# Moving the expert phase's start-up work (bias scaling, first weight copy, Sigmoid table load, TensorE warm-up) into the end of the two routing phases

A Trainium2 kernel in raw Bass, reviewed for correctness before it was run.

## The reference

~~~python
import numpy as np
import jax
import jax.numpy as jnp
def _softmax(x, axis=-1):
    return jax.nn.softmax(x, axis=axis)
def _gelu(x):
    return jax.nn.gelu(x, approximate=True)
def _silu(x):
    return jax.nn.silu(x)
def _sigmoid(x):
    return jax.nn.sigmoid(x)
def _layernorm(x, axis=-1, eps=1e-05):
    m = jnp.mean(x, axis=axis, keepdims=True)
    v = jnp.var(x, axis=axis, keepdims=True)
    return (x - m) / jnp.sqrt(v + eps)
def _scatter_add(tgt, idx, src, axis=0):
    return tgt.at[idx].add(src)
def _segment_sum(src, seg, n):
    return jax.ops.segment_sum(src, seg, n)
kernel_name = 'mk_macaron_d1_jaxref_r8_068b1b'
def setup_inputs(seed: int=0):
    np.random.seed(seed)
    _w = jnp.asarray
    def _L0_attn_setup():
        import jax, jax.numpy as jnp
        import numpy as np
        HEADS = 16
        PHI = (1.0 + np.sqrt(5.0)) / 2.0
        def phi_bias(L):
            pos = jnp.arange(L, dtype=jnp.float32) * PHI % 1.0
            dist = jnp.abs(pos[:, None] - pos[None, :])
            return jnp.log(jnp.exp(-dist) + 1e-08)
        key = jax.random.key(seed)
        k1, k2, k3, k4 = jax.random.split(key, 4)
        B, L, D = (2, 256, 128)
        x = jax.random.normal(k1, (B, L, D), dtype=jnp.float32)
        w_qkv = jax.random.normal(k2, (D, 3 * D), dtype=jnp.float32) * D ** (-0.5)
        w_proj = jax.random.normal(k3, (D, D), dtype=jnp.float32) * D ** (-0.5)
        b_proj = jax.random.normal(k4, (D,), dtype=jnp.float32) * 0.01
        return {'x': x, 'w_qkv': w_qkv, 'w_proj': w_proj, 'b_proj': b_proj}
    _L0_attn_in = _L0_attn_setup()
    def _L0_ffn_setup():
        import jax, jax.numpy as jnp
        import numpy as np
        DIM = 128
        HIDDEN = 512
        E = 8
        B, S = (2, 512)
        key = jax.random.key(seed)
        ks = jax.random.split(key, 8)
        sd = 1.0 / np.sqrt(DIM)
        sh = 1.0 / np.sqrt(HIDDEN)
        return {'x': jax.random.normal(ks[0], (B, S, DIM), dtype=jnp.float32), 'router_w': jax.random.uniform(ks[1], (DIM, E), jnp.float32, -sd, sd), 'router_b': jax.random.uniform(ks[2], (E,), jnp.float32, -sd, sd), 'w1': jax.random.uniform(ks[3], (E, DIM, 2 * HIDDEN), jnp.float32, -sd, sd), 'b1': jax.random.uniform(ks[4], (E, 2 * HIDDEN), jnp.float32, -sd, sd), 'w2': jax.random.uniform(ks[5], (E, HIDDEN, DIM), jnp.float32, -sh, sh), 'b2': jax.random.uniform(ks[6], (E, DIM), jnp.float32, -sh, sh)}
    _L0_ffn_in = _L0_ffn_setup()
    _d = {'L0_attn_x': _L0_attn_in['x'], 'L0_attn_w_qkv': _L0_attn_in['w_qkv'], 'L0_attn_w_proj': _L0_attn_in['w_proj'], 'L0_attn_b_proj': _L0_attn_in['b_proj'], 'L0_ffn_router_w': _L0_ffn_in['router_w'], 'L0_ffn_router_b': _L0_ffn_in['router_b'], 'L0_ffn_w1': _L0_ffn_in['w1'], 'L0_ffn_b1': _L0_ffn_in['b1'], 'L0_ffn_w2': _L0_ffn_in['w2'], 'L0_ffn_b2': _L0_ffn_in['b2']}
    _x0 = _d['L0_attn_x']
    _d['L0_attn_x'] = jax.random.normal(jax.random.fold_in(jax.random.key(seed), 1), (4, 1024, 128), dtype=_x0.dtype)
    del _x0
    return _d
def reference(L0_attn_x, L0_attn_w_qkv, L0_attn_w_proj, L0_attn_b_proj, L0_ffn_router_w, L0_ffn_router_b, L0_ffn_w1, L0_ffn_b1, L0_ffn_w2, L0_ffn_b2):
    def _L0_attn_ref(x, w_qkv, w_proj, b_proj):
        import jax, jax.numpy as jnp
        import numpy as np
        HEADS = 16
        PHI = (1.0 + np.sqrt(5.0)) / 2.0
        def phi_bias(L):
            pos = jnp.arange(L, dtype=jnp.float32) * PHI % 1.0
            dist = jnp.abs(pos[:, None] - pos[None, :])
            return jnp.log(jnp.exp(-dist) + 1e-08)
        B, L, D = x.shape
        H = HEADS
        Dh = D // H
        scale = Dh ** (-0.5)
        qkv = (x @ w_qkv).reshape(B, L, 3, H, Dh)
        q = jnp.transpose(qkv[:, :, 0], (0, 2, 1, 3))
        k = jnp.transpose(qkv[:, :, 1], (0, 2, 1, 3))
        v = jnp.transpose(qkv[:, :, 2], (0, 2, 1, 3))
        attn = jnp.einsum('bhid,bhjd->bhij', q, k) * scale
        attn = attn + phi_bias(L)[None, None]
        attn = jax.nn.softmax(attn, axis=-1)
        out = jnp.einsum('bhij,bhjd->bhid', attn, v)
        out = jnp.transpose(out, (0, 2, 1, 3)).reshape(B, L, D)
        return out @ w_proj + b_proj
    def _L0_ffn_ref(x, router_w, router_b, w1, b1, w2, b2):
        import jax, jax.numpy as jnp
        import numpy as np
        DIM = 128
        HIDDEN = 512
        E = 8
        B, S = (2, 512)
        logits = jnp.einsum('bsd,de->bse', x, router_w) + router_b
        probs = jax.nn.softmax(logits, axis=-1)
        top1 = jnp.argmax(probs, axis=-1)
        out = jnp.zeros_like(x)
        for i in range(E):
            h = jnp.einsum('bsd,df->bsf', x, w1[i]) + b1[i]
            a, g = jnp.split(h, 2, axis=-1)
            y = jnp.einsum('bsh,hd->bsd', a * jax.nn.sigmoid(g), w2[i]) + b2[i]
            out = out + jnp.where((top1 == i)[..., None], y, 0.0)
        return out
    x = L0_attn_x
    x = x + 0.5 * _L0_ffn_ref(_layernorm(x, axis=-1), L0_ffn_router_w, L0_ffn_router_b, L0_ffn_w1, L0_ffn_b1, L0_ffn_w2, L0_ffn_b2)
    x = x + _L0_attn_ref(_layernorm(x, axis=-1), L0_attn_w_qkv, L0_attn_w_proj, L0_attn_b_proj)
    x = x + 0.5 * _L0_ffn_ref(_layernorm(x, axis=-1), L0_ffn_router_w, L0_ffn_router_b, L0_ffn_w1, L0_ffn_b1, L0_ffn_w2, L0_ffn_b2)
    return x
_drawn_inputs = setup_inputs
def setup_inputs(seed=0):
    import zlib
    import numpy as np
    out = dict(_drawn_inputs(seed))
    spreads = {}
    factors = {'L0_attn_b_proj': 3.85, 'L0_ffn_b1': 3.219}
    for name, (base, spread) in spreads.items():
        noise = np.random.default_rng([zlib.crc32(name.encode()), seed]).standard_normal(out[name].shape)
        drawn = base * np.exp(spread * noise) if base else spread * noise
        out[name] = jnp.asarray(drawn.astype(out[name].dtype))
    for name, factor in factors.items():
        out[name] = (out[name] * factor).astype(out[name].dtype)
    return out
~~~

## The kernel before

This version passed the check below.

Parts that the change does not touch are left out, as marked.

~~~python
from contextlib import ExitStack
import concourse.bass as bass
from concourse import mybir
P = 128
D = 128
B, L = 4, 1024
NTOK = B * L
NT = NTOK // P
HEADS, DH = 16, 8
NHEAD = B * HEADS
E, HID = 8, 512
ET = NT + E - 1
REGION = NTOK + P
SPARE = E - 1
ROW = 2 * D + 1
W1 = 2 * HID + 2 * HID // P
KT = L // P
HALF = 512
QUART = 256
VW = DH + 1
COMBO = 9 * DH
BIAS0, BIASN = COMBO, 6 * KT
MAX0 = BIAS0 + BIASN
TROWS = MAX0 + 2
SLOTS = 5
PARTS = "mhl", "hml"
STORES = 4
SROWS = 4 * DH
DIMSTEP = HEADS * 2 * L
SLOTSTEP = DH * DIMSTEP
BATCHSTEP = SLOTS * SLOTSTEP
PBLK = L
AHEAD = 5
LEAD = 2
XBUF = 4
NBUF = 4
LN_EPS = 1e-5
ALU = mybir.AluOpType
ACT = mybir.ActivationFunctionType
AX = mybir.AxisListType
F32 = mybir.dt.float32
BF16 = mybir.dt.bfloat16
I32 = mybir.dt.int32
C_ID, C_TRI, C_ONE, C_IOTA, C_BASE, C_CARRY, C_TOK, C_TILE = 0, 128, 256, 384, 392, 400, 440, 472
C_BASES = C_TILE + ET
C_PART = C_BASES + E
C_DIAG = C_PART + 1
C_END = C_DIAG + KT * P
class Mem:
    def __init__(self, nc, ctx):
        self.nc, self.ctx = nc, ctx
    def sb(self, name, shape, dt=F32):
        return self.ctx.enter_context(self.nc.sbuf_tensor(name, shape, dt))
    def ps(self, name, shape, dt=F32):
        return self.ctx.enter_context(self.nc.psum_tensor(name, shape, dt))
    def sem(self, name):
        return self.ctx.enter_context(self.nc.semaphore(name))
def scatter_group(nc, pool, d, g, n):
    row = ROW
    for t in range(4 * n, 4 * n + 4):
        pool.indirect_dma_start(
            out=d.sorted[g.turn], out_offset=bass.IndirectOffsetOnAxis(ap=g.pos[:, t:t + 1], axis=0),
            in_=g.rows[:, t * row:(t + 1) * row], in_offset=None).then_inc(g.s_put, 16)
def load_rows(sp, d, g, tag, n, row):
    sp.dma_start(g.xs[:, n, :], d.sorted[tag][bass.ds(row, P), :]).then_inc(g.s_xs[n], 16)
def tile_row_of(sp, g, i):
    return sp.value_load(g.trow[0:1, bass.ds(i, 1)], min_val=0, max_val=E * REGION + (SPARE - 1) * P)
def load_first_rows(sp, d, g, tag):
    sp.wait_ge(g.s_plan, 1)
    rows = [tile_row_of(sp, g, n) for n in range(XBUF - 1)]
    sp.wait_ge(g.s_spare[tag], 16)
    sp.wait_ge(g.s_put, 16 * NT)
    for n, row in enumerate(rows):
        load_rows(sp, d, g, tag, n, row)
# ... lines 75 to 89 left out
def plan_tiles(nc, dve, g, p):
# ... lines 91 to 113 left out
    nc.vector.tensor_reduce(p.eidf[:], p.before[:], AX.X, ALU.add)
    nc.vector.tensor_tensor(p.below[:], p.before[:], p.gap[:].unsqueeze(1).to_broadcast([P, ET, E]), ALU.mult)
    dve.drain()
    nc.vector.tensor_scalar(g.eid[:], p.eidf[0:1, :], float(E - 1), None, ALU.min)
    nc.vector.tensor_tensor(p.before[:], p.before[:], p.step[:].unsqueeze(1).to_broadcast([P, ET, E]),
                            ALU.mult)
    nc.vector.tensor_reduce(p.limit[:], p.below[:], AX.X, ALU.add)
    dve.drain()
    nc.vector.tensor_reduce(p.rows[:], p.before[:], AX.X, ALU.add)
    nc.vector.tensor_scalar(p.limit[:], p.limit[:], p.top[:, 0:1], None, ALU.add)
    dve.drain()
    nc.vector.tensor_tensor(p.rows[:], p.rows[:], tile_row, ALU.add)
    dve.drain()
    nc.vector.tensor_tensor(g.trow[:], p.rows[0:1, :], p.limit[0:1, :], ALU.min).then_inc(g.s_plan, 1)
    nc.vector.tensor_tensor(g.twice[:], p.rows[:], p.limit[:], ALU.subtract)
    dve.drain()
    nc.vector.tensor_scalar(g.twice[:], g.twice[:], g.const[:, C_PART:C_PART + 1], float(NTOK), ALU.is_gt,
                            ALU.mult)
def phase_first(nc, d, g):
    groups = NT // 4
    with ExitStack() as ctx:
        m = Mem(nc, ctx)
        def sem(name):
            return m.sem(f"s_{name}_first")
        def sb(name, shape, dt=F32):
            return m.sb(f"{name}_first", shape, dt)
        def banks(name):
            return [m.ps(f"{name}{s}_first", [P, HALF]) for s in range(2)]
        stats, mv = sb("stats", [P, 2, 4, 6]), sb("mv", [P, 2, 4, 2])
        var, std, rstd = (sb(n, [P, 2, 4]) for n in ("var", "std", "rstd"))
        xT = sb("xT", [P, 2, HALF])
        psT = banks("psT")
        s_var, s_std, s_xn, s_tp, s_xT, s_used = (
            sem(n) for n in ("var", "std", "xn", "tp", "xT", "used"))
        xn, xt = g.xn, g.xt
        s_src = [sem(f"src{n}") for n in range(groups)]
        psL = banks("psL")
        logit, eq, row = (sb(n, [P, 2, 4, E]) for n in ("logit", "eq", "row"))
        hot, upto = sb("hot", [P, 2, E, 5]), sb("upto", [P, 2, E, 5])
        best, pick, posf = (sb(n, [P, 2, 4]) for n in ("best", "pick", "posf"))
        s_upto, s_rank, s_read, s_pos = sem("upto"), sem("rank"), sem("read"), sem("pos")
        plan = Plan(m, "first", psL[groups % 2])
        s_small = sem("small")
        block = ctx.enter_context(nc.Block(no_gpsimd_drain=True))
        def cols(n):
            return slice(n * HALF, (n + 1) * HALF)
        def live(n):
            return 0 <= n < groups
        @block.sync
        def _(sp):
            for n in range(groups):
                sp.dma_start(xt[:, 4 * n:4 * n + 4, :], d.x[:, cols(n)].rearrange("p (j d) -> p j d", d=D))\
                    .then_inc(s_src[n], 16)
                if n == 0:
                    sp.dma_start(g.const[:, 0:C_DIAG], d.const[:, 0:C_DIAG]).then_inc(s_small, 16)
                    sp.dma_start(g.wr[:], d.router_w).then_inc(s_small, 16)
# ... lines 170 to 172 left out
            fill_spare(sp, d, "a", g.s_spare["a"])
            sp.dma_start(g.w1, d.w1).then_inc(g.s_w, 16)
            sp.dma_start(g.w2, d.w2).then_inc(g.s_w, 16)
            sp.dma_start(g.b2, d.b2.partition_broadcast(P)).then_inc(g.s_w, 16)
            sp.dma_start(g.const[:, C_DIAG:], d.const[:, C_DIAG:]).then_inc(g.s_later, 16)
            sp.dma_start(g.wqkv[:], d.w_qkv).then_inc(g.s_later, 16)
# ... lines 179 to 183 left out
        def _(pool):
# ... lines 185 to 188 left out
            pool.wait_ge(g.s_spare["a"], 16)
            pool.wait_ge(g.s_put, 16 * NT)
        @block.vector
        def _(dve):
# ... lines 193 to 200 left out
            for t in range(-2, groups + 1):
# ... lines 202 to 215 left out
                if place:
                    dve.wait_ge(s_rank, t)
                    nc.vector.tensor_tensor(row[:, o], hot[:, o, :, 1:5].rearrange("p e j -> p j e"),
                                            psL[o][:, 4 * E:8 * E].rearrange("p (j e) -> p j e", e=E),
                                            ALU.mult).then_inc(s_read, 1)
                dve.drain()
                if choose:
# ... lines 223 to 242 left out
                if live(fresh):
                    nc.vector.tensor_scalar(var[:, s, :], mv[:, s, :, 1], LN_EPS, None, ALU.add)\
                        .then_inc(s_var, 1)
                if choose:
# ... lines 247 to 250 left out
                    nc.vector.tensor_copy(hot[:, s, :, 0], upto[:, o, :, 4] if t else
                                          g.const[:, C_BASE:C_BASE + E])
                    dve.drain()
                    nc.vector.tensor_tensor_scan(
                        upto[:, s].rearrange("p e j -> p (e j)"), g.const[:, C_CARRY:C_CARRY + 5 * E],
                        hot[:, s].rearrange("p e j -> p (e j)"), 0.0, ALU.mult, ALU.add)\
                        .then_inc(s_upto, 1)
                if live(fresh):
                    dve.wait_ge(s_std, fresh + 1)
                    nc.vector.reciprocal(rstd[:, s, :], std[:, s, :])
                    dve.drain()
            plan_tiles(nc, dve, g, plan)
        @block.tensor
        def _(pe):
            pe.wait_ge(s_small, 3 * 16)
            def turn(n):
                s = n % 2
                pe.wait_ge(s_xn, n + 1)
                if n >= 2:
                    pe.wait_ge(s_xT, n - 1)
                for j in range(4):
                    last = nc.tensor.transpose(psT[s][:, j * D:(j + 1) * D], xn[:, 4 * n + j, 0:D], g.ident)
                last.then_inc(s_tp, 1)
            def use(n):
                s = n % 2
# ... lines 276 to 278 left out
                for j in range(4):
                    last = nc.tensor.matmul(psL[s][:, j * E:(j + 1) * E], xT[:, s, j * D:(j + 1) * D],
                                            g.wr[:], start=True, stop=True)
                last.then_inc(s_used, 1)
            def rank(n):
# ... lines 284 to 286 left out
                nc.tensor.matmul(out, g.const[:, C_TRI:C_TRI + P],
                                 hot[:, s, :, 1:5].rearrange("p e j -> p j e"), start=True, stop=False)
                nc.tensor.matmul(out, g.const[:, C_ONE:C_ONE + P],
                                 upto[:, s, :, 0:4].rearrange("p e j -> p j e"), start=False,
                                 stop=True).then_inc(s_rank, 1)
                if n == groups - 1:
                    nc.tensor.matmul(psL[1 - s][:, 0:E], g.const[:, C_ONE:C_ONE + P], upto[:, s, :, 4],
                                     start=True, stop=True).then_inc(plan.s_cnt, 1)
            for t in range(-2, groups):
                if live(t + 1):
                    turn(t + 1)
                    use(t + 1)
                if live(t):
                    rank(t)
        @block.scalar
        def _(act):
            for t in range(-2, groups + 1):
                n, s = t + 1, (t + 1) % 2
                if live(n):
                    act.wait_ge(s_tp, n + 1)
                    if n >= 2:
                        act.wait_ge(s_used, n - 1)
                    nc.scalar.copy(xT[:, s, :], psT[s][:]).then_inc(s_xT, 1)
                n, s = t + 2, t % 2
                if live(n):
                    act.wait_ge(s_var, n + 1)
                    nc.scalar.activation(std[:, s, :], var[:, s, :], ACT.Sqrt).then_inc(s_std, 1)
def phase_attend(nc, d, g):
    groups = NT // 4
    with ExitStack() as ctx:
        m = Mem(nc, ctx)
        def banks(name):
            return [m.ps(f"{name}{s}_attend", [P, HALF]) for s in range(2)]
        stats, mv = m.sb("stats_attend", [P, 2, 4, 6]), m.sb("mv_attend", [P, 2, 4, 2])
        var, std, rstd = (m.sb(f"{n}_attend", [P, 2, 4]) for n in ("var", "std", "rstd"))
        xn, xT = m.sb("xn_attend", [P, 2, HALF]), m.sb("xT_attend", [P, 2, HALF])
        g.part = part = g.big[:, 2 * KT * PBLK - groups * 2 * 3 * HALF // 2:].bitcast(BF16)\
            .rearrange("p (n z a c) -> p n z a c", n=groups, z=2, a=3)
        minus = m.sb("minus", [P, P], BF16)
        psT, psV = m.ps("psT_attend", [P, HALF]), m.ps("psV_attend", [P, HALF])
        psM = m.ps("psM_attend", [P, 2, HALF])
        ORDER = [0, 4, 1, 5, 2]
# ... lines 329 to 334 left out
        s_s, s_max = g.s_s, g.s_max
        block = ctx.enter_context(nc.Block(no_gpsimd_drain=True))
        x = g.xt
        def cols(n):
# ... lines 339 to 369 left out
        def _(dve):
            nc.vector.tensor_scalar(minus[:], g.ident, -1.0, None, ALU.mult).then_inc(s_prep, 1)
            nc.vector.tensor_scalar(g.wqkv[:, 0:D], g.wqkv[:, 0:D], float(DH) ** -0.5, None, ALU.mult)\
                .then_inc(s_prep, 1)
            def maximum(n):
                dve.wait_ge(s_s, n + 1)
                nc.vector.tensor_reduce(g.nmax[0][:, ORDER[n]:ORDER[n] + 1], psM[:], AX.XY, ALU.max,
                                        negate=True).then_inc(s_max, 1)
            for t in range(-2, groups):
                n, s = t + 1, (t + 1) % 2
# ... lines 380 to 418 left out
        def _(pe):
            pe.wait_ge(s_prep, 2)
            def project(n, z):
# ... lines 422 to 426 left out
                nc.tensor.matmul(psQ[z][s][:], g.wqkv[:, z * D:(z + 1) * D], xT[:, s, :],
                                 start=True, stop=True).then_inc(s_qk, 1)
            def score(n):
                qt, u = ORDER[n], 2 * (n % 2)
# ... lines 431 to 480 left out
        def _(act):
            for t in range(-2, groups):
                n, s = t + 1, (t + 1) % 2
                if live(n):
                    act.wait_ge(s_tp, n + 1)
                    if n >= 2:
                        act.wait_ge(s_vp, n - 1)
                    nc.scalar.copy(xT[:, s, :], psT[:]).then_inc(s_xT, 1)
                if live(t):
                    for z in range(2):
# ... lines 491 to 501 left out
                if live(n):
                    for z in range(2):
                        act.wait_ge(s_qk, 2 * n + z + 1)
                        nc.scalar.copy(piece(n, z, "h"), psQ[z][s][:]).then_inc(s_hi, 1)
def phase_experts(nc, d, g, tag):
    to = d.results[tag]
    with ExitStack() as ctx:
        m = Mem(nc, ctx)
        xs, s_xs = g.xs, g.s_xs
        xb = m.sb(f"xb{tag}", [P, XBUF, D])
        ids = m.sb(f"ids{tag}", [P, XBUF], I32)
        xsT = m.sb(f"xsT{tag}", [P, 2, P])
        w1s = m.sb(f"w1s{tag}", [P, 2, W1])
        sig = m.sb(f"sig{tag}", [P, 2, HID])
        hid = m.sb(f"hid{tag}", [P, 2, HID])
        y = m.sb(f"y{tag}", [P, 2, D])
        warm = m.sb(f"warm{tag}", [1, 1])
        psA = [m.ps(f"psA{tag}{s}", [P, HID]) for s in range(2)]
        psG = [m.ps(f"psG{tag}{s}", [P, HID]) for s in range(2)]
        psY = [m.ps(f"psY{tag}{s}", [P, 512]) for s in range(2)]
        psX = m.ps(f"psX{tag}", [P, 512])
        S = {n: m.sem(f"s_{n}{tag}") for n in
             ("xt", "xsT", "w1s", "h", "sig", "hid", "id", "yp", "y", "go")}
        s_st = [m.sem(f"s_st{tag}{s}") for s in range(2)]
        block = ctx.enter_context(nc.Block(no_gpsimd_drain=True))
        T = ET
        LOOPS = (T - 7) // XBUF
        AFTER = XBUF + XBUF * LOOPS
        def steps(eng, step):
            for i in range(1 - XBUF, XBUF):
                step(i, i, i, 0)
            with eng.Fori(0, LOOPS) as q:
                for r in range(XBUF, 2 * XBUF):
                    step(q * XBUF + r, r, None, q)
            for i in range(AFTER, T + 1):
                step(i, i, i, 0)
        def live(at, lag):
            return at is None or 0 <= at - lag < T
        def later(at, lag, n):
            return at is None or at - lag >= n
        @block.sync
# ... lines 543 to 551 left out
        def _(pool):
            def step(i, r, at, q):
                if live(at, 1):
# ... lines 555 to 557 left out
                    pool.indirect_dma_start(
                        out=to, in_=y[:, s, :], in_offset=None,
                        bounds_check=NTOK - 1, oob_is_err=False,
                        out_offset=bass.IndirectOffsetOnAxis(
                            ap=ids[:, (r + 3) % XBUF:(r + 3) % XBUF + 1], axis=0)).then_inc(s_st[s], 16)
            steps(pool, step)
            for s in range(2):
                pool.wait_ge(s_st[s], 16 * ((T + 1 - s) // 2))
        @block.tensor
        def _(pe):
            pe.wait_ge(g.s_w, 48)
            def step(i, r, at, q):
                s = r % 2
                if live(at, 0):
                    pe.wait_ge(S["xsT"], i + 1)
                    pe.wait_ge(S["w1s"], i + 1)
                    for a, (ps, used) in enumerate(((psG[s], "sig"), (psA[s], "hid"))):
                        if later(at, 0, 2):
                            pe.wait_ge(S[used], i - 1)
                        for c in range(4):
                            lo = (1 - a) * HID + c * P
                            last = nc.tensor.matmul(ps[:, c * P:(c + 1) * P], w1s[:, s, lo:lo + P],
                                                    xsT[:, s, :], start=True, stop=True)
                        last.then_inc(S["h"], 1)
                if live(at, -1):
                    pe.wait_ge(s_xs[(r + 1) % XBUF], 16 * (q + (r + 1) // XBUF + 1))
                    if later(at, -1, 1):
                        pe.wait_ge(S["xsT"], i + 1)
                    nc.tensor.transpose(psX[:, 0:P], xs[:, (r + 1) % XBUF, 0:D], g.ident)\
                        .then_inc(S["xt"], 1)
                if live(at, 1):
                    e = pe.value_load(g.eid[0:1, bass.ds(i - 1, 1)], min_val=0, max_val=E - 1)
                    pe.wait_ge(S["hid"], i)
                    if later(at, 1, 2):
                        pe.wait_ge(S["y"], i - 2)
                    for c in range(4):
                        last = nc.tensor.matmul(psY[1 - s][:, 0:D], hid[:, 1 - s, c * P:(c + 1) * P],
                                                g.w2[:, bass.ds(e * HID + c * P, P)],
                                                start=(c == 0), stop=(c == 3))
                    last.then_inc(S["yp"], 1)
            steps(pe, step)
        @block.vector
        def _(dve):
            dve.wait_ge(g.s_w, 48)
            nc.vector.tensor_scalar(g.b2, g.b2, 0.5, None, ALU.mult)
            dve.drain()
            def expert(i):
                return dve.value_load(g.eid[0:1, bass.ds(i, 1)], min_val=0, max_val=E - 1)
            def step(i, r, at, q):
                s = r % 2
                if live(at, -1):
                    e = expert(i + 1)
                    if later(at, -1, 2):
                        dve.wait_ge(S["h"], 2 * i)
                        dve.wait_ge(S["hid"], i)
                    nc.vector.tensor_copy(w1s[:, 1 - s, :], g.w1[:, bass.ds(e * W1, W1)])\
                        .then_inc(S["w1s"], 1)
                    dve.wait_ge(s_xs[(r + 1) % XBUF], 16 * (q + (r + 1) // XBUF + 1))
                    if later(at, -1, XBUF):
                        dve.wait_ge(s_st[1 - s], 16 * (2 * q + (r - 3) // 2 + 1))
                    nc.vector.tensor_tensor(xb[:, (r + 1) % XBUF, :], g.b2[:, bass.ds(e * D, D)],
                                            xs[:, (r + 1) % XBUF, D + 1:], ALU.add)
                    nc.vector.tensor_tensor(ids[:, (r + 1) % XBUF:(r + 1) % XBUF + 1],
                                            xs[:, (r + 1) % XBUF, D:D + 1],
                                            g.twice[:, bass.ds(i + 1, 1)], ALU.max).then_inc(S["id"], 1)
                if live(at, 1):
                    more = xb[:, (r + 3) % XBUF, :]
                    dve.drain()
                    dve.wait_ge(S["yp"], i)
                    if later(at, 1, 2):
                        dve.wait_ge(s_st[1 - s], 16 * (2 * q + (r - 3) // 2 + 1))
                    last = nc.vector.scalar_tensor_tensor(
                        out=y[:, 1 - s, :], in0=psY[1 - s][:, 0:D], scalar=0.5, in1=more,
                        op0=ALU.mult, op1=ALU.add)
                    last.then_inc(S["y"], 1)
                if live(at, 0):
                    if later(at, 0, 2):
                        dve.wait_ge(S["yp"], i - 1)
                    for c in range(4):
                        if c == 0:
                            dve.wait_ge(S["h"], 2 * i + 2)
                            dve.wait_ge(S["sig"], i + 1)
                        last = nc.vector.scalar_tensor_tensor(
                            out=hid[:, s, c * P:(c + 1) * P], in0=psA[s][:, c * P:(c + 1) * P],
                            scalar=w1s[:, s, 2 * HID + c:2 * HID + c + 1],
                            in1=sig[:, s, c * P:(c + 1) * P], op0=ALU.add, op1=ALU.mult)
                    last.then_inc(S["hid"], 1)
            steps(dve, step)
        @block.scalar
        def _(act):
            nc.scalar.activation(warm[:], g.const[0:1, 0:1], ACT.Sigmoid)
            def step(i, r, at, q):
                s = r % 2
                if live(at, 0):
                    act.wait_ge(S["h"], 2 * i + 1)
                    if later(at, 0, 2):
                        act.wait_ge(S["hid"], i - 1)
                    for c in range(4):
                        b = 2 * HID + 4 + c
                        last = nc.scalar.activation(sig[:, s, c * P:(c + 1) * P],
                                                    psG[s][:, c * P:(c + 1) * P], ACT.Sigmoid,
                                                    bias=w1s[:, s, b:b + 1])
                    last.then_inc(S["sig"], 1)
                if live(at, -1):
                    act.wait_ge(S["xt"], i + 2)
                    if later(at, -1, 2):
                        act.wait_ge(S["h"], 2 * i)
                    nc.scalar.copy(xsT[:, 1 - s, :], psX[:, 0:P]).then_inc(S["xsT"], 1)
# ... lines 666 to 702 left out
def phase_attention_last(nc, d, g):
    with ExitStack() as ctx:
# ... lines 705 to 748 left out
        N = NHEAD
        ORDER = [0, 4, 1, 5, 2, 6, 3, 7]
        TURN = 16 * NBUF
        BANK = [n % 3 for n in range(TURN - 1)] + [1]
        BANK_AGE = [min(a for a in range(1, TURN) if BANK[n - a] == BANK[n]) for n in range(TURN)]
# ... lines 754 to 761 left out
        def live(at, head):
            return at is None or 0 <= at + head < N
        def later(at, head, n):
            return at is None or at + head >= n
        def filled(q, r, head):
# ... lines 767 to 772 left out
        def _(sp):
# ... lines 774 to 831 left out
            load_num(sp, d, g, 3)
            sp.dma_start(g.w1, d.w1).then_inc(g.s_w, 16)
            sp.dma_start(g.w2, d.w2).then_inc(g.s_w, 16)
            sp.dma_start(g.b2, d.b2.partition_broadcast(P)).then_inc(g.s_w, 16)
            load_first_rows(sp, d, g, "b")
        @block.tensor
        def _(pe):
# ... lines 839 to 929 left out
            def rank(n):
# ... lines 931 to 935 left out
                nc.tensor.matmul(out, g.const[:, C_ONE:C_ONE + P],
                                 upto[:, s, :, 0:4].rearrange("p e j -> p j e"), start=False,
                                 stop=True).then_inc(s_rank, 1)
                if n == groups - 1:
                    nc.tensor.matmul(psL[1 - s][:, 0:E], g.const[:, C_ONE:C_ONE + P], upto[:, s, :, 4],
                                     start=True, stop=True).then_inc(plan.s_cnt, 1)
            def between(at, p):
                if (at, p) == (N - 2, 0):
# ... lines 944 to 954 left out
            def spread(n):
# ... lines 956 to 960 left out
                for j in range(4):
                    k = 4 * s + j
                    last = nc.tensor.matmul(psD[s][:, j * P:(j + 1) * P], pickhead[:, k * P:(k + 1) * P],
                                            g.rec[:, (B - 1) % 2, :], start=True, stop=True)
                last.then_inc(s_spread, 1)
            steps(pe, step, -2, N + 1)
            for t in range(0, groups):
                if is_group(t + 1) and t + 1 >= LEAD:
                    turn(t + 1)
                if t == 3:
                    spread(groups - 2)
                    spread(groups - 1)
                if is_group(t + 3):
                    project(t + 3)
                if is_group(t + 1):
                    use(t + 1)
                rank(t)
        @block.vector
        def _(dve):
            nc.vector.memset(psV[:], 0.0).then_inc(s_one, 1)
            for s in range(2):
                nc.vector.memset(vst[s][:, :, DH:VW], 1.0).then_inc(s_one, 1)
            for s in range(2):
                nc.vector.memset(mpart[s][:, 2:4, :], 0.0).then_inc(s_one, 1)
            def step(i, r, at, q):
                for n in range(KT):
                    if at == N - 4 and n in (3, 5):
                        reciprocals(n // 2 - 1)
                    if at == N - 3 and n == 5:
                        reciprocals(2)
                    if n == 2 and live(at, 1):
                        dve.wait_ge(s_mp, i + 2)
                        if later(at, 1, 2):
                            dve.wait_ge(s_mr[(r + 3) % NBUF], 64 * filled(q, r, -1))
                        nc.vector.transpose(mrow[(r + 1) % 2][:],
                                            mpart[(r + 1) % 2][:].rearrange("p a t -> p (a t)"))\
                            .then_inc(s_mt, 1)
                    if live(at, 2) and (at != -2 or n >= AHEAD):
# ... lines 999 to 1002 left out
                        nc.vector.tensor_reduce(nmax[r % 2][:, qt:qt + 1], psS[n % 2][:], AX.XY, ALU.max,
                                                negate=True).then_inc(s_max, 1)
            def reciprocals(b):
                dve.wait_ge(g.s_den_in[b], 16)
# ... lines 1007 to 1009 left out
            def divide_last(n):
# ... lines 1011 to 1014 left out
                nc.vector.tensor_tensor(aT[:, n % 2, :], g.num[:, (B - 1) % 2, n % 2 * HALF:(n % 2 + 1) * HALF],
                                        psD[n % 2][:], ALU.mult).then_inc(s_aT_last, 1)
            def new_x(n):
                dve.wait_ge(s_o, n + 1)
# ... lines 1019 to 1045 left out
            for t in range(-2, groups + 1):
# ... lines 1047 to 1071 left out
                if place:
                    dve.wait_ge(s_rank, t)
                    nc.vector.tensor_tensor(row[:, o], hot[:, o, :, 1:5].rearrange("p e j -> p j e"),
                                            psL[o][:, 4 * E:8 * E].rearrange("p (j e) -> p j e", e=E),
                                            ALU.mult).then_inc(s_read, 1)
                dve.drain()
                if place:
# ... lines 1079 to 1090 left out
                if choose:
# ... lines 1092 to 1098 left out
                    nc.vector.tensor_tensor_scan(
                        upto[:, s].rearrange("p e j -> p (e j)"), g.const[:, C_CARRY:C_CARRY + 5 * E],
                        hot[:, s].rearrange("p e j -> p (e j)"), 0.0, ALU.mult, ALU.add)\
                        .then_inc(s_upto, 1)
                if ahead == groups - 3:
                    reciprocals(B - 1)
                if is_group(fresh) and fresh < LEAD:
                    dve.drain()
                    inverse_root(s)
                elif is_group(fresh):
                    dve.wait_ge(s_std, fresh + 1 - LEAD)
                    nc.vector.reciprocal(rstd[:, s, :], std[:, s, :])
                    dve.drain()
                    nc.vector.scalar_tensor_tensor(out=less[:, s, :], in0=mv[:, s, :, 0], scalar=-1.0,
                                                   in1=rstd[:, s, :], op0=ALU.mult, op1=ALU.mult)\
                        .then_inc(s_rs, 1)
            plan_tiles(nc, dve, g, plan)
        @block.scalar
        def _(act):
            def step(i, r, at, q):
                for n in range(16):
                    if live(at, 0):
                        act.wait_ge(s_t, 16 * i + n + 1)
                        if n == 0 and later(at, 0, 2):
                            act.wait_ge(s_pv, i - 1)
                        if n == 0 and at in (0, 1):
                            for b in (2 * at, 2 * at + 1):
                                act.wait_ge(g.s_out[b], 32 * STORES)
                        kt, half = n // 2, n % 2
                        lo = kt * PBLK + half * HALF
                        nc.scalar.activation(prob[r % 2][:, lo:lo + HALF], psE[BANK[16 * (r % NBUF) + n]][:],
                                             ACT.Exp).then_inc(s_exp, 1)
                    if n == 0 and r % 2 == 1 and live(at, -2):
                        act.wait_ge(s_pv, i - 1)
                        s = (r - 3) // 2 % 2
                        if later(at, -3, 4):
                            act.wait_ge(s_os[s], 32 * (q + (r - 3) // 4))
                        nc.scalar.copy(osum[s][:], psV[:]).then_inc(s_ev, 1)
                    if at is not None and n % 4 == 3:
                        between(at, n // 4)
            def turned(n):
                s = n % 2
                act.wait_ge(s_tp, n + 1)
                if n >= 2:
                    act.wait_ge(s_used, n - 1)
                nc.scalar.copy(xT[:, s, :], psT).then_inc(s_xT, 1)
            def between(at, p):
                if (at, p) == (N - 1, 1):
                    turned(0)
                if (at, p) == (N, 3):
                    turned(1)
                    nc.scalar.activation(warm[:], g.const[0:1, 0:1], ACT.Sqrt)
            def normalise(n):
                s = n % 2
# ... lines 1153 to 1155 left out
                                                bias=less[:, s, j:j + 1], scale=rstd[:, s, j:j + 1])
                last.then_inc(s_xn, 1)
            for n in (6, 7):
                for z in range(2):
                    store_parts(act, d, g, n, z)
            nc.scalar.activation(warm[:], g.const[0:1, 0:1], ACT.Exp)
            steps(act, step, -1, 66)
            for n in range(LEAD, groups):
                act.wait_ge(s_var, n + 1)
                nc.scalar.activation(std[:, n % 2, :], var[:, n % 2, :], ACT.Sqrt).then_inc(s_std, 1)
                normalise(n)
                turned(n)
        @block.gpsimd
        def _(pool):
            pool.wait_ge(s_one, 5)
            nc.gpsimd.memset(none[:], 0.0)
            pool.drain()
            diag = g.const[:, C_DIAG:C_DIAG + KT * P].rearrange("p (k q) -> p k q", q=P)
            def step(i, r, at, q):
                if live(at, 1):
                    mp, nm = mpart[(r + 1) % 2], nmax[(r + 1) % 2]
                    pool.wait_ge(s_max, 8 * (i + 2))
                    if later(at, 1, 2):
                        pool.wait_ge(s_mt, i)
                    if later(at, 0, 2):
                        pool.wait_ge(s_pv, i - 1)
                    nc.gpsimd.tensor_tensor(mp[:, 0, :], nm[:], none[:], ALU.add)
                    pool.drain()
                    nc.gpsimd.tensor_tensor(mp[:, 1, :], nm[:], mp[:, 0, :], ALU.subtract).then_inc(s_mp, 1)
                if live(at, 0):
                    if not live(at, 1):
                        pool.wait_ge(s_pv, i - 1)
                    nc.gpsimd.tensor_copy(
                        vst[r % 2][:, :, 0:DH].unsqueeze(1),
                        g.v[:, bass.ds(i, 1), :, :]).then_inc(s_vst, 1)
                    for h in range(2):
                        pool.wait_ge(s_exp, 16 * i + 8 * (h + 1))
                        dst = diag_blocks(prob[r % 2], h)
                        nc.gpsimd.tensor_tensor(dst, dst, diag[:, 4 * h:4 * h + 4, :],
                                                ALU.mult).then_inc(s_diag, 1)
                        if at is not None:
                            ahead(at, h)
# ... lines 1198 to 1223 left out
            for t in range(groups):
                pool.wait_ge(s_pos, t + 1)
                scatter_group(nc, pool, d, g, t)
            pool.wait_ge(g.s_put, 16 * NT)
class Names:
    pass
def build(nc, ins, out):
# ... lines 1231 to 1233 left out
    d.sorted = {turn: nc.dram_tensor(f"sorted_{turn}", (E * REGION + SPARE * P, ROW), F32,
                                     kind="Internal").ap() for turn in "ab"}
    d.y = nc.dram_tensor("results", (NTOK, D), F32, kind="Internal").ap()
    d.results = {"a": d.y, "b": out}
    d.sums = nc.dram_tensor("weighted_sums", (NHEAD, 32, L), F32, kind="Internal").ap()
    d.rec = nc.dram_tensor("reciprocals", (B, HEADS, L), F32, kind="Internal").ap()
    d.qk = nc.dram_tensor("qk_parts", (B, SLOTS, DH, HEADS, 2, L), BF16, kind="Internal").ap()
    with ExitStack() as ctx:
# ... lines 1242 to 1246 left out
        g.ident = g.const[:, C_ID:C_ID + P]
        g.wr = m.sb("wr", [P, E])
        g.br = m.sb("br", [P, E])
        g.wqkv = m.sb("wqkv", [P, 3 * D])
        g.wproj = m.sb("wproj", [P, D])
        g.bproj = m.sb("bproj", [P, D])
        g.s_later = m.sem("s_later")
        g.s_filled = {turn: m.sem(f"s_filled_{turn}") for turn in "ab"}
        g.s_spare = {turn: m.sem(f"s_spare_{turn}") for turn in "ab"}
        g.pos = m.sb("pos", [P, NT], I32)
        g.xs = m.sb("xs", [P, XBUF, ROW])
        g.eid = m.sb("eid", [1, ET], I32)
        g.trow = m.sb("trow", [1, ET], I32)
        g.twice = m.sb("twice", [P, ET])
        def experts(tag):
            g.s_w, g.s_put, g.s_plan = (m.sem(f"s_{n}{tag}") for n in ("w", "put", "plan"))
            g.s_xs = [m.sem(f"s_xs{tag}{n}") for n in range(XBUF)]
            g.turn = tag
        with ExitStack() as ectx:
            em = Mem(nc, ectx)
            g.w1, g.w2 = em.sb("w1a", [P, E * W1])[:], em.sb("w2a", [P, E * HID])[:]
            g.b2 = em.sb("b2a", [P, E * D])[:]
            experts("a")
            phase_first(nc, d, g)
            phase_experts(nc, d, g, "a")
# ... lines 1272 to 1296 left out
def kernel(L0_attn_x, L0_attn_w_qkv, L0_attn_w_proj, L0_attn_b_proj, L0_ffn_router_w, L0_ffn_router_b,
# ... lines 1298 to 1338 left out
    const[:, C_CARRY:C_CARRY + 5 * E] = np.tile([0.0, 1.0, 1.0, 1.0, 1.0], E)
# ... lines 1340 to 1364 left out
    ins = [nc.dram_tensor(n, a.shape, mybir.dt.from_np(a.dtype), kind="ExternalInput").ap()
           for n, a in arrays.items()]
    out = nc.dram_tensor("out_x", (NTOK, D), F32, kind="ExternalOutput").ap()
# ... lines 1368 to 1374 left out
~~~

## The change

The expert phase used to open with work that does not depend on the sorted rows: halving `b2`, copying the first tile's expert weights into `w1s`, and loading the Sigmoid table. The change does this at the end of the preceding phase, while the row scatter is still in flight, with `w1s` now allocated globally so that it survives between blocks. It also adds eight dummy fp32 matmuls, started once 26 of the 32 scatters have landed, so that TensorE's clock is warm when the first tile arrives. The `w1s` semaphore counts one fewer, because tile 0 is now ordered by the block boundary.

~~~diff
--- before.py
+++ after.py
@@ -31,8 +31,9 @@
 BATCHSTEP = SLOTS * SLOTSTEP
 PBLK = L
 AHEAD = 5
 LEAD = 2
+SCATTERED, RUNUP = 26, 8
 XBUF = 4
 NBUF = 4
 LN_EPS = 1e-5
 ALU = mybir.AluOpType
@@ -128,8 +129,18 @@
     nc.vector.tensor_tensor(g.twice[:], p.rows[:], p.limit[:], ALU.subtract)
     dve.drain()
     nc.vector.tensor_scalar(g.twice[:], g.twice[:], g.const[:, C_PART:C_PART + 1], float(NTOK), ALU.is_gt,
                             ALU.mult)
+def ready_first_tile(nc, dve, g):
+    dve.wait_ge(g.s_w, 48)
+    nc.vector.tensor_scalar(g.b2, g.b2, 0.5, None, ALU.mult)
+    dve.drain()
+    e = dve.value_load(g.eid[0:1, 0:1], min_val=0, max_val=E - 1)
+    nc.vector.tensor_copy(g.w1s[:, 0, :], g.w1[:, bass.ds(e * W1, W1)])
+def run_up(nc, pe, g, bank):
+    pe.wait_ge(g.s_put, 16 * SCATTERED)
+    for _ in range(RUNUP):
+        nc.tensor.matmul(bank[:, 0:2 * P], g.const[:, C_ONE:C_ONE + P], g.const[:, 0:2 * P], start=True, stop=True)
 def phase_first(nc, d, g):
     groups = NT // 4
     with ExitStack() as ctx:
         m = Mem(nc, ctx)
@@ -153,8 +164,9 @@
         best, pick, posf = (sb(n, [P, 2, 4]) for n in ("best", "pick", "posf"))
         s_upto, s_rank, s_read, s_pos = sem("upto"), sem("rank"), sem("read"), sem("pos")
         plan = Plan(m, "first", psL[groups % 2])
         s_small = sem("small")
+        warm = sb("warm", [1, 1])
         block = ctx.enter_context(nc.Block(no_gpsimd_drain=True))
         def cols(n):
             return slice(n * HALF, (n + 1) * HALF)
         def live(n):
@@ -259,8 +271,9 @@
                     dve.wait_ge(s_std, fresh + 1)
                     nc.vector.reciprocal(rstd[:, s, :], std[:, s, :])
                     dve.drain()
             plan_tiles(nc, dve, g, plan)
+            ready_first_tile(nc, dve, g)
         @block.tensor
         def _(pe):
             pe.wait_ge(s_small, 3 * 16)
             def turn(n):
@@ -297,8 +310,9 @@
                     turn(t + 1)
                     use(t + 1)
                 if live(t):
                     rank(t)
+            run_up(nc, pe, g, psT[0])
         @block.scalar
         def _(act):
             for t in range(-2, groups + 1):
                 n, s = t + 1, (t + 1) % 2
@@ -310,8 +324,9 @@
                 n, s = t + 2, t % 2
                 if live(n):
                     act.wait_ge(s_var, n + 1)
                     nc.scalar.activation(std[:, s, :], var[:, s, :], ACT.Sqrt).then_inc(s_std, 1)
+            nc.scalar.activation(warm[:], g.const[0:1, 0:1], ACT.Sigmoid)
 def phase_attend(nc, d, g):
     groups = NT // 4
     with ExitStack() as ctx:
         m = Mem(nc, ctx)
@@ -510,13 +525,12 @@
         xs, s_xs = g.xs, g.s_xs
         xb = m.sb(f"xb{tag}", [P, XBUF, D])
         ids = m.sb(f"ids{tag}", [P, XBUF], I32)
         xsT = m.sb(f"xsT{tag}", [P, 2, P])
-        w1s = m.sb(f"w1s{tag}", [P, 2, W1])
+        w1s = g.w1s
         sig = m.sb(f"sig{tag}", [P, 2, HID])
         hid = m.sb(f"hid{tag}", [P, 2, HID])
         y = m.sb(f"y{tag}", [P, 2, D])
-        warm = m.sb(f"warm{tag}", [1, 1])
         psA = [m.ps(f"psA{tag}{s}", [P, HID]) for s in range(2)]
         psG = [m.ps(f"psG{tag}{s}", [P, HID]) for s in range(2)]
         psY = [m.ps(f"psY{tag}{s}", [P, 512]) for s in range(2)]
         psX = m.ps(f"psX{tag}", [P, 512])
@@ -569,9 +583,10 @@
             def step(i, r, at, q):
                 s = r % 2
                 if live(at, 0):
                     pe.wait_ge(S["xsT"], i + 1)
-                    pe.wait_ge(S["w1s"], i + 1)
+                    if later(at, 0, 1):
+                        pe.wait_ge(S["w1s"], i)
                     for a, (ps, used) in enumerate(((psG[s], "sig"), (psA[s], "hid"))):
                         if later(at, 0, 2):
                             pe.wait_ge(S[used], i - 1)
                         for c in range(4):
@@ -597,11 +612,8 @@
                     last.then_inc(S["yp"], 1)
             steps(pe, step)
         @block.vector
         def _(dve):
-            dve.wait_ge(g.s_w, 48)
-            nc.vector.tensor_scalar(g.b2, g.b2, 0.5, None, ALU.mult)
-            dve.drain()
             def expert(i):
                 return dve.value_load(g.eid[0:1, bass.ds(i, 1)], min_val=0, max_val=E - 1)
             def step(i, r, at, q):
                 s = r % 2
@@ -609,10 +621,11 @@
                     e = expert(i + 1)
                     if later(at, -1, 2):
                         dve.wait_ge(S["h"], 2 * i)
                         dve.wait_ge(S["hid"], i)
-                    nc.vector.tensor_copy(w1s[:, 1 - s, :], g.w1[:, bass.ds(e * W1, W1)])\
-                        .then_inc(S["w1s"], 1)
+                    if later(at, -1, 1):
+                        nc.vector.tensor_copy(w1s[:, 1 - s, :], g.w1[:, bass.ds(e * W1, W1)])\
+                            .then_inc(S["w1s"], 1)
                     dve.wait_ge(s_xs[(r + 1) % XBUF], 16 * (q + (r + 1) // XBUF + 1))
                     if later(at, -1, XBUF):
                         dve.wait_ge(s_st[1 - s], 16 * (2 * q + (r - 3) // 2 + 1))
                     nc.vector.tensor_tensor(xb[:, (r + 1) % XBUF, :], g.b2[:, bass.ds(e * D, D)],
@@ -644,9 +657,8 @@
                     last.then_inc(S["hid"], 1)
             steps(dve, step)
         @block.scalar
         def _(act):
-            nc.scalar.activation(warm[:], g.const[0:1, 0:1], ACT.Sigmoid)
             def step(i, r, at, q):
                 s = r % 2
                 if live(at, 0):
                     act.wait_ge(S["h"], 2 * i + 1)
@@ -974,8 +986,9 @@
                     project(t + 3)
                 if is_group(t + 1):
                     use(t + 1)
                 rank(t)
+            run_up(nc, pe, g, psT)
         @block.vector
         def _(dve):
             nc.vector.memset(psV[:], 0.0).then_inc(s_one, 1)
             for s in range(2):
@@ -1112,8 +1125,9 @@
                     nc.vector.scalar_tensor_tensor(out=less[:, s, :], in0=mv[:, s, :, 0], scalar=-1.0,
                                                    in1=rstd[:, s, :], op0=ALU.mult, op1=ALU.mult)\
                         .then_inc(s_rs, 1)
             plan_tiles(nc, dve, g, plan)
+            ready_first_tile(nc, dve, g)
         @block.scalar
         def _(act):
             def step(i, r, at, q):
                 for n in range(16):
@@ -1164,8 +1178,9 @@
                 act.wait_ge(s_var, n + 1)
                 nc.scalar.activation(std[:, n % 2, :], var[:, n % 2, :], ACT.Sqrt).then_inc(s_std, 1)
                 normalise(n)
                 turned(n)
+            nc.scalar.activation(warm[:], g.const[0:1, 0:1], ACT.Sigmoid)
         @block.gpsimd
         def _(pool):
             pool.wait_ge(s_one, 5)
             nc.gpsimd.memset(none[:], 0.0)
@@ -1255,8 +1270,9 @@
         g.s_spare = {turn: m.sem(f"s_spare_{turn}") for turn in "ab"}
         g.pos = m.sb("pos", [P, NT], I32)
         g.xs = m.sb("xs", [P, XBUF, ROW])
         g.eid = m.sb("eid", [1, ET], I32)
+        g.w1s = m.sb("w1s", [P, 2, W1])
         g.trow = m.sb("trow", [1, ET], I32)
         g.twice = m.sb("twice", [P, ET])
         def experts(tag):
             g.s_w, g.s_put, g.s_plan = (m.sem(f"s_{n}{tag}") for n in ("w", "put", "plan"))
~~~

## The check

The check is the build for the chip, then a run in the instruction-level simulator with its race detector on. The run must end, and the outputs must be finite and agree with the reference within bounds. The ways it can end:

A. it passes
B. a data race: two accesses to the same memory (SBUF, PSUM or DRAM) that nothing orders, a PSUM bank conflict among them
C. a semaphore race: a wait that different increments can meet, or an increment or clear that is not ordered with a wait and can change what the wait sees
D. deadlock or hang: instructions wait on each other for ever, whether the build finds the cycle, the simulator stops, or the run times out
E. NaN or inf turns up in an output or on the way
F. wrong values: finite, but they differ from the reference by more than the check allows
G. a read of memory that was never written or still holds another tile's data, or an access out of bounds
H. the build refuses the kernel: no space, an operand or instruction that the hardware rules do not allow, or a check of the builder such as low-precision accumulation
I. the chip stops the program with an error

## The review, before the run

**Wait on `g.s_put` in `run_up` (least trusted).** `scatter_group` issues four indirect DMAs per group, each with `.then_inc(g.s_put, 16)`. Over eight groups that is 32 DMAs and a final value of 512.

Pool waits only on `s_pos` between groups, never on an earlier scatter. Up to 32 of these DMAs can therefore be in flight on one semaphore.

All earlier waits shown on `s_put` ask for the total, `16 * NT`, which only one set of increments can reach. The new `pe.wait_ge(g.s_put, 16 * SCATTERED)` asks for 416. Any mix of increments from the 32 DMAs that sums to 416 meets it, including partial counts from more than 26.

The Trainium skill's DMA page ("DMA: Bandwidth & Descriptors") says that in-flight DMAs sharing a semaphore can fill each other's count, and that sharing a queue does not order their completions. No data hangs on this wait, because `run_up` reads only `g.const`. The wait is still ambiguous as a semaphore event.

The rest of the visible code avoids this form. `s_src` has one semaphore per group, `s_xs` one per slot, and `s_st` one per parity even on Pool's queue. `s_small` and `s_w` are awaited only at their totals. A detector that examines semaphores would object here, in `phase_first`, before any numbers are compared.

**`S["w1s"]` counts.** Tile 0 no longer increments, since `later(at, -1, 1)` is false at `at = -1`. Tile j ≥ 1 brings the count to j. PE waits for `i` when `later(at, 0, 1)` holds, in the loop as well. The counts are exact.

**`w1s` slot 0.** DVE writes it in `ready_first_tile` with no increment. PE, ACT and DVE read it in the next block. The end of the `nc.Block` must order this, and `no_gpsimd_drain=True` suggests the other engines drain there. PE's `value_load` of `g.eid` comes after the same boundary. The slot is rewritten for tile 2 only after `S["h"]` ≥ 2 and `S["hid"]` ≥ 1, as before.

**`b2`, `w1` and `eid`.** `dve.wait_ge(g.s_w, 48)` covers all three weight DMAs. `b2` is halved once per load, then drained. `eid` was written several drains before the `value_load`. Safe.

**Deadlock.** SP issues the weight DMAs without needing the plan, and `s_plan` fires inside `plan_tiles`, before DVE's new wait. PE reaches `run_up` after the last `rank`, so DVE can finish `s_pos` and Pool can finish the scatters. There is no cycle.

**PSUM.** In `phase_first` ACT last reads `psT[0]` at n = 6. `use(7)` must see n = 7's `s_xT`, and ACT runs in order, so that read is over. `Plan` uses `psL[0]`, another bank. In the last attention phase `psT` is a single 512-column view last read in `turned(7)`; the same argument applies, though its declaration is not shown. The dummy output is 256 fp32 columns, within one bank, and is never read.

**Sigmoid warm-up.** ACT has waited on `s_tp`, which follows PE's `s_small` wait, so `g.const[0:1, 0:1]` is loaded. The last phase already owns a `warm` tile.

**Space.** `w1s` is 2 × 1032 × 4 = 8256 bytes per partition and now lives through attention as well. A rough tally of that phase (rows 33 KB, probabilities 64 KB, values 16 KB, operand buffers and constants) leaves room under 208 KiB, but the hidden allocations keep this open.

**Numerics.** The real computations are unchanged and only move earlier. The dummy matmuls have finite inputs.

Chances: A 38%, B 5%, C 47%, D 2%, E 1%, F 1%, G 1%, H 4%, I 1%.

Forecast: C.

## The result

The version failed with a semaphore race.

~~~text
SemaphoreRace: PE (I-707) waits for semaphore $106 s_puta >= 416, which can be met by Pool (I-124) (incremented it to 16), Pool (I-127) (incremented it to 32), Pool (I-130) (incremented it to 48), Pool (I-133) (incremented it to 64), Pool (I-137) (incremented it to 80), Pool (I-140) (incremented it to 96), Pool (I-143) (incremented it to 112), Pool (I-146) (incremented it to 128), Pool (I-150) (incremented it to 144), Pool (I-153) (incremented it to 160), Pool (I-156) (incremented it to 176), Pool (I-159) (incremented it to 192), Pool (I-163) (incremented it to 208), Pool (I-166) (incremented it to 224), Pool (I-169) (incremented it to 240), Pool (I-172) (incremented it to 256), Pool (I-176) (incremented it to 272), Pool (I-179) (incremented it to 288), Pool (I-182) (incremented it to 304), Pool (I-185) (incremented it to 320), Pool (I-189) (incremented it to 336), Pool (I-192) (incremented it to 352), Pool (I-195) (incremented it to 368), Pool (I-198) (incremented it to 384), Pool (I-202) (incremented it to 400), Pool (I-205) (incremented it to 416) and also by Pool (I-143) (incremented it to 112), Pool (I-146) (incremented it to 128), Pool (I-150) (incremented it to 144), Pool (I-153) (incremented it to 160), Pool (I-156) (incremented it to 176), Pool (I-159) (incremented it to [cut]
~~~

## The repair

A later version passed the same check. Against the failing version:

~~~diff
--- before.py
+++ after.py
@@ -26,19 +26,19 @@
 PARTS = "mhl", "hml"
 STORES = 4
 SROWS = 4 * DH
 DIMSTEP = HEADS * 2 * L
 SLOTSTEP = DH * DIMSTEP
 BATCHSTEP = SLOTS * SLOTSTEP
 PBLK = L
 AHEAD = 5
 LEAD = 2
-SCATTERED, RUNUP = 26, 8
+RUNUP, RUNGROUP = 8, 6
 XBUF = 4
 NBUF = 4
 LN_EPS = 1e-5
 ALU = mybir.AluOpType
 ACT = mybir.ActivationFunctionType
 AX = mybir.AxisListType
 F32 = mybir.dt.float32
 BF16 = mybir.dt.bfloat16
 I32 = mybir.dt.int32
@@ -56,18 +56,20 @@
         return self.ctx.enter_context(self.nc.psum_tensor(name, shape, dt))
     def sem(self, name):
         return self.ctx.enter_context(self.nc.semaphore(name))
 def scatter_group(nc, pool, d, g, n):
     row = ROW
     for t in range(4 * n, 4 * n + 4):
         pool.indirect_dma_start(
             out=d.sorted[g.turn], out_offset=bass.IndirectOffsetOnAxis(ap=g.pos[:, t:t + 1], axis=0),
             in_=g.rows[:, t * row:(t + 1) * row], in_offset=None).then_inc(g.s_put, 16)
+    if n == RUNGROUP:
+        pool.sem_inc(g.s_near, 1)
 def load_rows(sp, d, g, tag, n, row):
     sp.dma_start(g.xs[:, n, :], d.sorted[tag][bass.ds(row, P), :]).then_inc(g.s_xs[n], 16)
 def tile_row_of(sp, g, i):
     return sp.value_load(g.trow[0:1, bass.ds(i, 1)], min_val=0, max_val=E * REGION + (SPARE - 1) * P)
 def load_first_rows(sp, d, g, tag):
     sp.wait_ge(g.s_plan, 1)
     rows = [tile_row_of(sp, g, n) for n in range(XBUF - 1)]
     sp.wait_ge(g.s_spare[tag], 16)
     sp.wait_ge(g.s_put, 16 * NT)
@@ -131,19 +133,19 @@
     nc.vector.tensor_scalar(g.twice[:], g.twice[:], g.const[:, C_PART:C_PART + 1], float(NTOK), ALU.is_gt,
                             ALU.mult)
 def ready_first_tile(nc, dve, g):
     dve.wait_ge(g.s_w, 48)
     nc.vector.tensor_scalar(g.b2, g.b2, 0.5, None, ALU.mult)
     dve.drain()
     e = dve.value_load(g.eid[0:1, 0:1], min_val=0, max_val=E - 1)
     nc.vector.tensor_copy(g.w1s[:, 0, :], g.w1[:, bass.ds(e * W1, W1)])
 def run_up(nc, pe, g, bank):
-    pe.wait_ge(g.s_put, 16 * SCATTERED)
+    pe.wait_ge(g.s_near, 1)
     for _ in range(RUNUP):
         nc.tensor.matmul(bank[:, 0:2 * P], g.const[:, C_ONE:C_ONE + P], g.const[:, 0:2 * P], start=True, stop=True)
 def phase_first(nc, d, g):
     groups = NT // 4
     with ExitStack() as ctx:
         m = Mem(nc, ctx)
         def sem(name):
             return m.sem(f"s_{name}_first")
         def sb(name, shape, dt=F32):
@@ -1270,18 +1272,19 @@
         g.s_spare = {turn: m.sem(f"s_spare_{turn}") for turn in "ab"}
         g.pos = m.sb("pos", [P, NT], I32)
         g.xs = m.sb("xs", [P, XBUF, ROW])
         g.eid = m.sb("eid", [1, ET], I32)
         g.w1s = m.sb("w1s", [P, 2, W1])
         g.trow = m.sb("trow", [1, ET], I32)
         g.twice = m.sb("twice", [P, ET])
         def experts(tag):
             g.s_w, g.s_put, g.s_plan = (m.sem(f"s_{n}{tag}") for n in ("w", "put", "plan"))
+            g.s_near = m.sem(f"s_near{tag}")
             g.s_xs = [m.sem(f"s_xs{tag}{n}") for n in range(XBUF)]
             g.turn = tag
         with ExitStack() as ectx:
             em = Mem(nc, ectx)
             g.w1, g.w2 = em.sb("w1a", [P, E * W1])[:], em.sb("w2a", [P, E * HID])[:]
             g.b2 = em.sb("b2a", [P, E * D])[:]
             experts("a")
             phase_first(nc, d, g)
             phase_experts(nc, d, g, "a")
~~~

## Which parts matter

Each of these was run through the same check:

- only the part of the repair at lines 1279 to 1279 (from `g.s_xs = [m.sem(f"s_xs{tag}{n}") for n in range(XBUF)]`) of the failing version: failed with a semaphore race, as before
- the repair without its part at lines 65 to 65 (from `def load_rows(sp, d, g, tag, n, row):`) of the failing version: deadlocked ("DeadlockException: Deadlock detected! / simulate(): machine quiescent with 37 timeline(s) still parked — deadlock: /   core 0 I-707: parked on DeviceAcquire { device: Engine { engine: PE, component: WAIT_STAGE }, role: OTHER, parts: DeviceParts { mask: 65535, mode: 0 } }")

## Why

**The fault.** The change adds one wait on a semaphore that many in-flight DMAs share, and it asks for less than their total:

`pe.wait_ge(g.s_put, 16 * SCATTERED)` with `SCATTERED, RUNUP = 26, 8`

The threshold is 16 × 26 = 416. The increments come from `scatter_group`, where each of four indirect DMAs ends in `.then_inc(g.s_put, 16)`. With `NT` = 32 tiles there are 32 such DMAs per turn, and the final value is 512.

Nothing visible makes one scatter wait for an earlier one to finish. The printed Pool loop, in `phase_attention_last`, waits only on `s_pos` between groups. The matching loop of `phase_first` is left out. The instruction numbers in the message fit the same shape: steps of three within four scatters, and a step of four at each group change.

**How the message arises.** The first list in the message has 26 entries, I-124 to I-205, taking the count from 16 to 416. The alternative list starts at I-143, the seventh scatter. It leaves out the first six, and 32 − 6 = 26 scatters remain, which again sum to 416. The text is cut before that list ends, so its last entry is arithmetic, not print.

Two different sets of increments meet one wait, so the wait does not say which scatters have landed. The waits on `16 * NT` escape this: 512 needs all 32.

**What the repair does.**
- `pe.wait_ge(g.s_near, 1)` removes the ambiguous threshold.
- `pool.sem_inc(g.s_near, 1)` under `if n == RUNGROUP:` supplies the only increment shown, after the scatters of group 6. By then 4 × 7 = 28 scatters have been issued.
- `g.s_near = m.sem(f"s_near{tag}")` gives each turn its own semaphore.
- `RUNGROUP = 6` names the group, and dropping `SCATTERED` is tidying.

The runs decide the roles. The declaration alone fails with the same race. The repair without the increment in `scatter_group` deadlocks, with PE I-707 parked; I-707 is also the waiter in the race message. In code order the wait stands in `run_up`, after PE's last `rank`. No instruction on any engine increments `s_near` in that version, so PE waits on an event that never comes. The printed message of that run names no semaphore race.

This cures the wait, because one increment has one meaning. The meaning has changed, though: PE now starts once Pool has passed the seventh group, not once the scatters' increments have reached 416. No data depends on that moment; whether the clock is still warm at the first tile was not measured.

The global `w1s`, the changed `S["w1s"]` counts, `ready_first_tile` and the moved Sigmoid activations are untouched by the repair, and the later version passes. They have nothing to do with the failure.

**Not settled.** The message names only `s_puta`. The second turn has the same wait through the shared `run_up`, but the printed failure does not reach it. Waiting for `16 * NT` in `run_up` should also be unambiguous, but it would give up the early start (not run).

## On a chip

Probably only the checker objects: the matmuls behind the wait read `g.const` and write a `psT` bank whose result nothing is shown to read, so a wait met by another mix of scatters would only move the warm-up in time. This rests on the code. The Trainium skill's page "DMA: Bandwidth & Descriptors" says the same pattern does real harm when data is consumed behind the wait, because other DMAs' completions can fill the count.

## The review in hindsight

The review named the line and the letter. The step that decided it was comparing thresholds with totals: "Over eight groups that is 32 DMAs and a final value of 512", set against a wait for 416, with the note that earlier waits "ask for the total, `16 * NT`, which only one set of increments can reach."

It also kept two questions apart. That "No data hangs on this wait" did not lead it to treat the wait as harmless to the check.

"Pool waits only on `s_pos` between groups" could be read only from the loop of the last attention phase, since the one in `phase_first` is left out. The instruction numbers in the message later fit it.

Other areas it examined, among them the `w1s` counts, the block boundary, PSUM and space (which it left open), are unchanged in the version that passes.

## What to carry to other kernels

When a change adds a wait on an existing DMA semaphore, count every increment that can be in flight and compare the threshold with the total. A threshold below the total, with nothing ordering the DMAs' completions, can be met by several sets of increments, and here the check rejected it although no data depends on the wait. If only a rough moment is needed, give it its own semaphore with a single increment at a known point in the issuing engine's code. Without a wait for those DMAs or a drain before it, such an increment marks that the DMAs were issued, not that their data has landed, so no access to that data may rely on it. Add that increment together with the wait: here the wait without it deadlocked.
